# A change to a kernel

A Trainium2 kernel in Tile for eight cores. Each change is traced through the code before it is run; then its result is given, and at the end why.

## The inputs

From the reference program:

~~~python
kernel_name = 'mk_prb_d2_jaxref_r4_18b752'
~~~

The reference program's inputs, by name, type and shape, before any split over the cores:

~~~text
L0_attn_x: bfloat16 [8, 512, 256]
L0_attn_W_DKV: bfloat16 [256, 64]
L0_attn_W_UK: bfloat16 [64, 256]
L0_attn_W_UV: bfloat16 [64, 256]
L0_attn_W_UQ: bfloat16 [256, 256]
L0_attn_W_O: bfloat16 [256, 256]
L0_ffn_w1_w: bfloat16 [1024, 256]
L0_ffn_w1_s: bfloat16 [1024]
L0_ffn_w2_w: bfloat16 [1024, 256]
L0_ffn_w2_s: bfloat16 [1024]
L0_ffn_h1_w: bfloat16 [1024, 1024]
L0_ffn_h1_s: bfloat16 [1024]
L0_ffn_h2_w: bfloat16 [1024, 1024]
L0_ffn_h2_s: bfloat16 [1024]
L0_ffn_w3_w: bfloat16 [256, 1024]
L0_ffn_w3_s: bfloat16 [256]
L1_attn_Wqkv: bfloat16 [768, 256]
L1_attn_Wout: bfloat16 [256, 256]
L1_attn_Wpos: bfloat16 [16, 4]
L1_attn_coeffs: bfloat16 [4, 101]
L1_ffn_controller: bfloat16 [256, 16, 4]
L1_ffn_f1: bfloat16 [256, 16, 4, 64]
L1_ffn_f2: bfloat16 [16, 4, 64, 256]
L1_ffn_bias: bfloat16 [16, 4, 64]
~~~

## The kernel

This version passes the check below.

~~~python
import numpy as np
import ml_dtypes
import concourse.bass as bass
import concourse.tile as tile
from concourse import mybir
from concourse.replica_groups import get_cc_xor_peer_info
BF = mybir.dt.bfloat16
F32 = mybir.dt.float32
I32 = mybir.dt.int32
A = mybir.ActivationFunctionType
OP = mybir.AluOpType
AX = mybir.AxisListType
_SHIFT = 20.0
_SUM_MIN = 1e-25
_SUM_MAX = 1e30
_BIAS_MAX = 15.0
_BATCH = ("core_a", "core_b", "hbm")
def input_shard_spec():
    return {"L0_attn_x": (_BATCH, None, None)}
def _const_bf16():
    c = np.zeros((128, 128 + 128 + 1024 + 32), np.float32)
    p = np.arange(128)
    c[:, 0:128] = np.eye(128)
    c[:, 128:256] = (np.arange(128)[None, :] >= p[:, None])
    u = np.abs(np.arange(1024) - 511).astype(np.float32)
    idx = np.round((u / np.float32(511)) * np.float32(127))
    idx = np.clip(idx, 0, 127)
    c[:, 256:288] = (p[:, None] // 16 == np.arange(32)[None, :])
    c[:, 288:1312] = np.maximum(idx[None, :] - p[:, None], 0) * (p[:, None] < 101)
    return c.astype(ml_dtypes.bfloat16)
def _const_f32():
    p = np.arange(128)
    c = np.zeros((128, 18), np.float32)
    c[:, 0] = (p // 16) % 2 == 0
    c[:, 1] = (p // 16) % 2 == 1
    c[:, 2:18] = np.linspace(0.0, 1e-6, 16, dtype=np.float32)[None, :]
    return c
def kernel(tc: tile.TileContext, ins: dict, outs: list) -> None:
    nc = tc.nc
    out = outs[0]
    cb_d = nc.inline_tensor(_const_bf16(), name="cb_const")
    cf_d = nc.inline_tensor(_const_f32(), name="cf_const")
    b_scr = nc.dram_tensor("b_scr", [16, 1024], F32)
    e_scr = nc.dram_tensor("e_scr", [16, 1024], BF)
    i_scr = nc.dram_tensor("i_scr", [32, 64, 256], BF)
    with (
        tc.sbuf_pool(name="wts", bufs=1) as wp,
        tc.sbuf_pool(name="act", bufs=1) as ap,
        tc.sbuf_pool(name="rot", bufs=4) as rp,
        tc.psum_pool(name="psc", bufs=2) as psc,
        tc.psum_pool(name="pctx", bufs=1) as pctx,
        tc.psum_pool(name="pmm", bufs=3) as pmm,
    ):
        with tc.block(schedule_with_timeline_sim=True):
            def load2(name, d, cols, eng=nc.sync):
                t = wp.tile([128, 2, cols], BF, name=name)
                eng.dma_start(t[:], d.rearrange("(a p) c -> p a c", p=128))
                return t
            def loadT(name, d, rows_, cols):
                t = wp.tile([128, cols // 128, rows_], BF, name=name)
                nc.sync.dma_start_transpose(t[:], d)
                return t
            warm = rp.tile([128, 512], BF, name="warm", tag="P", bufs=6)
            nc.vector.memset(warm[:], 0.0)
            wps = pmm.tile([128, 512], F32, name="mm", tag="mm")
            for _ in range(19):
                nc.tensor.matmul(wps[:], warm[:, 0:128], warm[:], start=True, stop=True)
            x_sb = ap.tile([128, 4, 256], BF, name="x_sb")
            nc.sync.dma_start(x_sb[:], ins["L0_attn_x"][:, :, :].rearrange("o (t p) d -> p (o t) d", p=128))
            ca = wp.tile([128, 288], BF, name="ca")
            nc.scalar.dma_start(ca[:], cb_d[:, 0:288])
            ident, causal, blk = ca[:, 0:128], ca[:, 128:256], ca[:, 256:288]
            cf = wp.tile([128, 18], F32, name="cf")
            nc.scalar.dma_start(cf[:], cf_d[:, :])
            maskE, maskO = cf[:, 0:1], cf[:, 1:2]
            wdkv = load2("wdkv", ins["L0_attn_W_DKV"][:, :], 64, nc.scalar)
            wuq = load2("wuq", ins["L0_attn_W_UQ"][:, :], 256, nc.scalar)
            wuk = wp.tile([64, 256], BF, name="wuk")
            nc.scalar.dma_start(wuk[:], ins["L0_attn_W_UK"][:, :])
            wuv = wp.tile([64, 256], BF, name="wuv")
            nc.scalar.dma_start(wuv[:], ins["L0_attn_W_UV"][:, :])
            w1T = loadT("w1T", ins["L0_ffn_w1_w"][:, :], 1024, 256)
            w2T = loadT("w2T", ins["L0_ffn_w2_w"][:, :], 1024, 256)
            rows = wp.tile([64, 128], BF, name="rows")
            for i, k in enumerate(("L0_ffn_w1_s", "L0_ffn_w2_s", "L0_ffn_h1_s", "L0_ffn_h2_s")):
                nc.gpsimd.dma_start(rows[8 * i : 8 * i + 8, :], ins[k][:].rearrange("(m p) -> m p", p=128))
            nc.gpsimd.dma_start(
                rows[32:64, :], ins["L1_ffn_bias"][:, :, :].rearrange("e s f -> (e s f)").rearrange("(m p) -> m p", p=128)
            )
            coef = wp.tile([4, 101], BF, name="coef")
            nc.gpsimd.dma_start(coef[:], ins["L1_attn_coeffs"][:, :])
            wposT = wp.tile([4, 16], BF, name="wposT")
            nc.gpsimd.dma_start(wposT[:], ins["L1_attn_Wpos"][:, :].rearrange("h f -> f h"), allow_slow_non_contiguous=True)
            w3s = wp.tile([128, 256], BF, name="w3s")
            nc.gpsimd.dma_start(w3s[:], ins["L0_ffn_w3_s"][:].partition_broadcast(128))
            h1T = loadT("h1T", ins["L0_ffn_h1_w"][:, :], 1024, 1024)
            cm = wp.tile([128, 1024], BF, name="cm")
            nc.sync.dma_start(cm[:], cb_d[:, 288:1312])
            h2T = loadT("h2T", ins["L0_ffn_h2_w"][:, :], 1024, 1024)
            w3T = loadT("w3T", ins["L0_ffn_w3_w"][:, :], 256, 1024)
            wo = load2("wo", ins["L0_attn_W_O"][:, :], 256)
            wqkvT = loadT("wqkvT", ins["L1_attn_Wqkv"][:, :], 768, 256)
            woutT = loadT("woutT", ins["L1_attn_Wout"][:, :], 256, 256)
            ctrl = wp.tile([128, 2, 2, 64], BF, name="ctrl")
            for i in range(2):
                nc.sync.dma_start(
                    ctrl[:, :, i, :], ins["L1_ffn_controller"][:, :, :].rearrange("d e s -> d (e s)").rearrange("(a p) c -> p a c", p=128)
                )
            def mmt(shape, dt=F32):
                return pmm.tile(shape, dt, name="mm", tag="mm")
            nh = ap.tile([128, 4], F32, name="nh")
            nc.gpsimd.memset(nh[:], -0.5)
            def transpose4(src, dst, flipped=None):
                for c in range(2):
                    ps = mmt([128, 512], BF)
                    for t in range(4):
                        nc.tensor.transpose(ps[:, 128 * t : 128 * t + 128], src[:, t, 128 * c : 128 * c + 128], ident)
                    nc.vector.tensor_copy(dst[:, c, :], ps[:])
                    if flipped is not None:
                        nc.vector.tensor_copy(
                            flipped[:, c, :].rearrange("p (t k) -> p t k", t=4),
                            ps[:].rearrange("p (t k) -> p t k", t=4)[:, :, ::-1],
                        )
            rec = ap.tile([128, 128], F32, name="rec")
            cnt = ap.tile([128, 2], BF, name="cnt")
            def count_safe(layer):
                r = rec[:, 64 * layer : 64 * layer + 64]
                ok = rp.tile([128, 64], F32, name="ok", tag="ok", bufs=2)
                nc.vector.tensor_scalar(ok[:], r, 1.0 / _SUM_MAX, None, OP.is_ge)
                nc.vector.scalar_tensor_tensor(
                    ok[:], r, 1.0 / _SUM_MIN, ok[:], OP.is_le, OP.mult, accum_out=cnt[:, layer : layer + 1]
                )
            def unsafe_flag():
                ps = mmt([1, 1])
                nc.tensor.matmul(ps[:], cnt[:, 0:1], ones[:], start=True, stop=False)
                nc.tensor.matmul(ps[:], b_ok[:], ones[0:16, :], start=False, stop=False)
                nc.tensor.matmul(ps[:], cnt[:, 1:2], ones[:], start=False, stop=True)
                flag = ap.tile([1, 1], I32, name="flag")
                nc.vector.tensor_scalar(flag[:], ps[:], 2 * 8192 + 16 - 0.5, None, OP.is_lt)
                return flag
            def safe_attention(qT, keys, v_sb, ctx, causal_layer):
                band = wp.tile([128, 896], F32, name="band", tag="w1T")
                if causal_layer:
                    nc.gpsimd.memset(band[:, 0:384], 0.0)
                    nc.gpsimd.memset(band[:, 384:896], -1e30)
                    nc.vector.tensor_tensor(band[:, 384:512], causal, ident, OP.subtract)
                    nc.vector.tensor_scalar(band[:, 384:512], band[:, 384:512], -1e30, None, OP.mult)
                with tc.For_i(0, 4, 1) as qt:
                    qx = rp.tile([128, 2, 128], BF, name="qx", tag="t2", bufs=2)
                    nc.vector.tensor_copy(qx[:], qT[:, :, bass.ds(qt * 128, 128)])
                    for h in range(16):
                        c = h // 8
                        rows_, kx = keys(h)
                        if not causal_layer:
                            band = wp.tile([128, 896], F32, name="band", tag="w1T")
                            nc.sync.dma_start(band[:], bass.AP(b_scr, 1024 * h, [[1, 128], [1, 896]]))
                        sps = psc.tile([128, 2, 512], F32, name="sps", tag="sps")
                        nc.tensor.matmul(sps[:, 0, :], qx[rows_, c, :], kx, start=True, stop=True)
                        lgt = rp.tile([128, 512], F32, name="lgt", tag="th", bufs=2)
                        if causal_layer:
                            nc.vector.scalar_tensor_tensor(
                                lgt[:], sps[:, 0, :], 0.25, band[:, bass.ds(384 - qt * 128, 512)], OP.mult, OP.add
                            )
                        else:
                            for kt in range(4):
                                k_ = slice(128 * kt, 128 * kt + 128)
                                nc.vector.scalar_tensor_tensor(
                                    lgt[:, k_], sps[:, 0, k_], 0.25, band[:, bass.ds(384 - 128 * kt + qt * 128, 128)], OP.mult, OP.add
                                )
                        st = rp.tile([128, 4], F32, name="sst", tag="sst")
                        nc.vector.tensor_reduce(st[:, 0:1], lgt[:], AX.X, OP.max)
                        nc.vector.tensor_scalar(st[:, 1:2], st[:, 0:1], -1.0, None, OP.mult)
                        P = rp.tile([128, 512], BF, name="P", tag="P", bufs=6)
                        nc.scalar.activation(P[:], lgt[:], A.Exp, bias=st[:, 1:2], accum_out=st[:, 2:3])
                        nc.vector.reciprocal(st[:, 3:4], st[:, 2:3])
                        tps = mmt([128, 512], BF)
                        for kt in range(4):
                            nc.tensor.transpose(tps[:, 128 * kt : 128 * kt + 128], P[:, 128 * kt : 128 * kt + 128], ident)
                        PT = rp.tile([128, 512], BF, name="PT", tag="P", bufs=6)
                        nc.vector.tensor_copy(PT[:], tps[:])
                        ops = mmt([128, 16])
                        for kt in range(4):
                            nc.tensor.matmul(
                                ops[:], PT[:, 128 * kt : 128 * kt + 128], v_sb[:, kt, h, 0:16], start=kt == 0, stop=kt == 3
                            )
                        nc.vector.tensor_scalar(
                            ctx[:, bass.ds(qt, 1), 16 * h : 16 * h + 16].rearrange("p a d -> p (a d)"), ops[:], st[:, 3:4], None, OP.mult
                        )
            eps = wp.tile([128, 1], F32, name="eps")
            nc.gpsimd.memset(eps[:], 1e-5)
            shift = wp.tile([128, 1], F32, name="shift")
            nc.gpsimd.memset(shift[:], -_SHIFT)
            ones = wp.tile([128, 1], BF, name="ones")
            nc.gpsimd.memset(ones[:], 1.0)
            blkf = ap.tile([128, 8], F32, name="blkf")
            nc.vector.tensor_copy(blkf[:], blk[:, 0:8])
            sc = wp.tile([128, 64], F32, name="sc")
            ps = mmt([128, 64], BF)
            nc.tensor.transpose(ps[:], rows[:], ident[0:64, 0:64])
            nc.vector.tensor_copy(sc[:], ps[:])
            w1h = wp.tile([128, 8], F32, name="w1h")
            nc.vector.tensor_scalar(w1h[:], sc[:, 0:8], 0.5, None, OP.mult)
            s12 = wp.tile([128, 8], F32, name="s12")
            nc.vector.tensor_tensor(s12[:], w1h[:], sc[:, 8:16], OP.mult)
            h1s, h2s, ebias = sc[:, 16:24], sc[:, 24:32], sc[:, 32:64]
            xn0 = ap.tile([128, 4, 256], BF, name="xn0")
            xn0T = ap.tile([128, 2, 512], BF, name="xn0T")
            st0 = ap.tile([128, 4, 6], F32, name="st0")
            mv0 = ap.tile([128, 4, 2], F32, name="mv0")
            rs0 = ap.tile([128, 4], F32, name="rs0")
            for i in range(2):
                for t in (2 * i, 2 * i + 1):
                    nc.vector.bn_stats(st0[:, t, :], x_sb[:, t, :])
                    nc.vector.bn_aggr(mv0[:, t, :], st0[:, t, :])
                pair = rs0[:, 2 * i : 2 * i + 2]
                nc.scalar.activation(pair, mv0[:, 2 * i : 2 * i + 2, 1], A.Sqrt, bias=eps[:])
                nc.vector.reciprocal(pair, pair)
                for t, eng in ((2 * i, nc.vector), (2 * i + 1, nc.gpsimd)):
                    eng.tensor_scalar(xn0[:, t, :], x_sb[:, t, :], mv0[:, t, 0:1], rs0[:, t : t + 1], OP.subtract, OP.mult)
                tp = mmt([128, 2, 256], BF)
                for c in range(2):
                    for t in range(2):
                        nc.tensor.transpose(tp[:, c, 128 * t : 128 * t + 128], xn0[:, 2 * i + t, 128 * c : 128 * c + 128], ident)
                cp = nc.scalar.copy if i else nc.vector.tensor_copy
                cp(xn0T[:, :, 256 * i : 256 * i + 256], tp[:])
            qT = ap.tile([128, 2, 512], BF, name="qT", bufs=2)
            kE = ap.tile([128, 2, 512], BF, name="kE")
            kO = ap.tile([128, 2, 512], BF, name="kO")
            v_sb = ap.tile([128, 4, 16, 17], BF, name="v_sb", bufs=2)
            nc.gpsimd.memset(v_sb[:, :, :, 16:17], 1.0)
            ckvT = ap.tile([64, 512], BF, name="ckvT")
            ps = mmt([64, 512])
            for a in range(2):
                nc.tensor.matmul(ps[:], wdkv[:, a, :], xn0T[:, a, :], start=a == 0, stop=a == 1)
            nc.vector.tensor_copy(ckvT[:], ps[:])
            def qk0(c):
                ps = mmt([128, 512])
                for a in range(2):
                    nc.tensor.matmul(ps[:], wuq[:, a, 128 * c : 128 * c + 128], xn0T[:, a, :], start=a == 0, stop=a == 1)
                nc.scalar.copy(qT[:, c, :], ps[:])
                ps = mmt([128, 512])
                nc.tensor.matmul(ps[:], wuk[:, 128 * c : 128 * c + 128], ckvT[:], start=True, stop=True)
                nc.scalar.activation(kE[:, c, :], ps[:], A.Copy, scale=maskE)
                nc.vector.tensor_scalar(kO[:, c, :], ps[:], maskO, None, OP.mult)
            qk0(0)
            for t in range(2):
                ps = mmt([128, 2, 256])
                for i in range(2):
                    tt = 2 * t + i
                    nc.tensor.matmul(ps[:, i, :], ckvT[:, 128 * tt : 128 * tt + 128], wuv[:], start=True, stop=True)
                nc.vector.tensor_copy(v_sb[:, 2 * t : 2 * t + 2, :, 0:16], ps[:].rearrange("p t (h d) -> p t h d", h=16))
            ctx = ap.tile([128, 4, 256], BF, name="ctx", bufs=2)
            def score(dst, qT, kx, rows_, c, kt, q0, W):
                nc.tensor.matmul(
                    dst, kx[rows_, c, 128 * kt : 128 * kt + 128], qT[rows_, c, q0 : q0 + W], start=True, stop=True
                )
            def keys0(h):
                r = 32 * (h % 8 // 2)
                return slice(r, r + 32), (kO if h % 2 else kE)[r : r + 32, h // 8, :]
            def pv(cps, P, v_sb, kt, q0, heads, g, qts, first, last):
                for n, i in enumerate(heads):
                    for qt in qts:
                        nc.tensor.matmul(
                            cps[:, qt, i, :],
                            P(n)[:, 128 * qt - q0 : 128 * qt - q0 + 128],
                            v_sb[:, kt, 4 * g + i, :],
                            start=first and n == 0 and qt == qts[0],
                            stop=last and n == len(heads) - 1 and qt == qts[-1],
                            skip_group_check=True,
                        )
            def scores4(qT, kE, kO, g, kt, q0, W):
                sps = psc.tile([128, 2, 2, 256], F32, name="sps", tag="sps")
                for par, kx in enumerate((kE, kO)):
                    for j in range(2):
                        r = 64 * (g % 2) + 32 * j
                        score(sps[:, j, par, 0:W], qT, kx, slice(r, r + 32), g // 2, kt, q0, W)
                P = rp.tile([128, 2, 2, 256], BF, name="P", tag="P", bufs=6)
                e = nc.scalar.activation(P[:, :, :, 0:W], sps[:, :, :, 0:W], A.Exp, bias=shift[:], scale=0.25)
                return P, e
            def scores2(qT, kx, g, kt, q0, W):
                sps = psc.tile([128, 2, 512], F32, name="sps", tag="sps")
                for j in range(2):
                    r = 64 * (g % 2) + 32 * j
                    score(sps[:, j, 0:W], qT, kx, slice(r, r + 32), g // 2, kt, q0, W)
                P = rp.tile([128, 2, 512], BF, name="P", tag="P", bufs=6)
                e = nc.scalar.activation(P[:, :, 0:W], sps[:, :, 0:W], A.Exp, bias=shift[:], scale=0.25)
                return P, e
            def behind(ins, other):
                tc.add_manual_dep(
                    ins.ins,
                    other.ins.name,
                    mybir.DependencyInfo(mybir.DependencyClass.NoSync, mybir.DependencyReason.DATA),
                    reason="order on the engine",
                )
            def finish_group(cps, g, rec, ctx):
                rg = rec[:, 16 * g : 16 * g + 16].rearrange("p (t r) -> p t r", t=4)
                nc.vector.reciprocal(rg, cps[:, :, :, 16])
                nc.vector.tensor_tensor(
                    ctx[:, :, 64 * g : 64 * g + 64].rearrange("p t (r d) -> p t r d", r=4),
                    cps[:, :, :, 0:16],
                    rg.unsqueeze(3).to_broadcast([128, 4, 4, 16]),
                    OP.mult,
                )
            state = {}
            def l0_front(g, kt):
                W = 512 - 128 * kt
                q0 = 128 * kt
                out_ = []
                if W <= 256:
                    P, e = scores4(qT, kE, kO, g, kt, q0, W)
                    diag = P[:, :, :, 0:128].rearrange("p j k q -> p (j k) q")
                    nc.vector.tensor_tensor(diag, diag, causal.unsqueeze(1).to_broadcast([128, 4, 128]), OP.mult)
                    out_.append((lambda n: P[:, n // 2, n % 2, :], range(4)))
                else:
                    for par, kx in enumerate((kE, kO)):
                        P, e = scores2(qT, kx, g, kt, q0, W)
                        diag = P[:, :, 0:128]
                        nc.vector.tensor_tensor(diag, diag, causal.unsqueeze(1).to_broadcast([128, 2, 128]), OP.mult)
                        out_.append((lambda n, P=P: P[:, n, :], (par, 2 + par)))
                state["exp"] = e
                return out_
            def l0_back(g, kt, parts):
                if kt == 0:
                    state["cps"] = pctx.tile([128, 4, 4, 17], F32, name="cps", tag="cps")
                for n, (P, heads) in enumerate(parts):
                    pv(state["cps"], P, v_sb, kt, 128 * kt, heads, g, range(kt, 4), kt == 0 and n == 0, kt == 3)
                if kt == 3:
                    finish_group(state["cps"], g, rec[:, 0:64], ctx)
            hT = ap.tile([128, 8, 512], BF, name="hT")
            u1 = ap.tile([128, 8, 512], BF, name="u1")
            g1 = u1
            g2 = ap.tile([128, 8, 512], BF, name="g2", tag="hT")
            def ffn_in(m):
                if m % 2:
                    pair = psc.tile([128, 2, 512], F32, name="sps", tag="sps")
                    pa, pb = pair[:, 0, :], pair[:, 1, :]
                else:
                    pa, pb = mmt([128, 512])[:], mmt([128, 512])[:]
                for w, p_ in ((w1T, pa), (w2T, pb)):
                    for a in range(2):
                        nc.tensor.matmul(p_, w[:, a, 128 * m : 128 * m + 128], xn0T[:, a, :], start=a == 0, stop=a == 1)
                th = rp.tile([128, 512], F32, name="th", tag="th", bufs=2)
                nc.scalar.activation(th[:], pa, A.Tanh, scale=w1h[:, m : m + 1])
                t2 = rp.tile([128, 512], F32, name="t2", tag="t2", bufs=2)
                nc.vector.scalar_tensor_tensor(t2[:], th[:], 1.0, pa, OP.add, OP.mult)
                nc.vector.scalar_tensor_tensor(hT[:, m, :], pb, s12[:, m : m + 1], t2[:], OP.mult, OP.mult)
            def ffn_h1(m):
                ps = mmt([128, 512])
                for a in range(8):
                    nc.tensor.matmul(ps[:], h1T[:, a, 128 * m : 128 * m + 128], hT[:, a, :], start=a == 0, stop=a == 7)
                nc.vector.tensor_scalar(u1[:, m, :], ps[:], h1s[:, m : m + 1], None, OP.mult)
            b_ok = wp.tile([16, 1], BF, name="b_ok")
            E = wp.tile([128, 16, 896], BF, name="E")
            At = wp.tile([101, 16], BF, name="At")
            e_sb = ap.tile([16, 1024], BF, name="e_sb", tag="xn1F")
            def bias_rows(i):
                psb = mmt([16, 512])
                nc.tensor.matmul(psb[:], At[:], cm[0:101, 512 * i : 512 * i + 512], start=True, stop=True)
                return psb
            def position_bias():
                psA = mmt([101, 16])
                nc.tensor.matmul(psA[:], coef[:], wposT[:], start=True, stop=True)
                nc.vector.tensor_scalar(At[:], psA[:], 1.0 / 127.0, None, OP.mult)
                lim = wp.tile([16, 2], F32, name="lim")
                for i in range(2):
                    ps = bias_rows(i)
                    e_ = e_sb[:, 512 * i : 512 * i + 512]
                    nc.vector.tensor_reduce(lim[:, i : i + 1], ps[:], AX.X, OP.max, apply_absolute_value=True)
                    nc.scalar.activation(e_, ps[:], A.Exp)
                nc.vector.tensor_scalar(lim[:, 1:2], lim[:, 1:2], _BIAS_MAX, None, OP.is_le)
                nc.vector.scalar_tensor_tensor(b_ok[:], lim[:, 0:1], _BIAS_MAX, lim[:, 1:2], OP.is_le, OP.mult)
                nc.sync.dma_start(e_scr[:, :], e_sb[:])
                nc.sync.dma_start(E[:], bass.AP(e_scr, 0, [[1, 128], [1024, 16], [1, 896]]))
            def store_bias():
                b_sb = ap.tile([16, 1024], F32, name="b_sb", tag="x1")
                for i in range(2):
                    nc.vector.tensor_copy(b_sb[:, 512 * i : 512 * i + 512], bias_rows(i)[:])
                nc.sync.dma_start(b_scr[:, :], b_sb[:])
            def load_f1(tag):
                t = wp.tile([128, 2, 4096], BF, name="f1", tag=tag)
                nc.sync.dma_start(
                    t[:], ins["L1_ffn_f1"][:, :, :, :].rearrange("d e s f -> d (e s f)").rearrange("(a p) c -> p a c", p=128)
                )
                return t
            f2 = wp.tile([128, 32, 256], BF, name="f2")
            nc.sync.dma_start(
                f2[:], ins["L1_ffn_f2"][:, :, :, :].rearrange("e s f d -> (e s f) d").rearrange("(a p) d -> p a d", p=128)
            )
            w3x = w3T
            nc.gpsimd.tensor_tensor(w3x[:], w3T[:], w3s[:].unsqueeze(1).to_broadcast([128, 8, 256]), OP.mult)
            quads = [(g, kt) for g in range(4) for kt in range(4)]
            parts = {}
            for m in range(8):
                ffn_in(m)
                if m == 1:
                    parts[0] = l0_front(*quads[0])
                if m == 3:
                    qk0(1)
                if m == 5:
                    parts[1] = l0_front(*quads[1])
                    l0_back(*quads[0], parts[0])
            for i in range(2, 17):
                if i < 16:
                    parts[i] = l0_front(*quads[i])
                l0_back(*quads[i - 1], parts[i - 1])
                if i >= 4 and i % 2 == 0:
                    ffn_h1(i // 2 - 2)
                if i == 4:
                    position_bias()
            ffn_h1(7)
            for m in range(4):
                gelu = nc.scalar.activation(g1[:, 2 * m : 2 * m + 2, :], u1[:, 2 * m : 2 * m + 2, :], A.Gelu)
                behind(gelu, state["exp"])
            count_safe(0)
            def turn_ctx(ctx):
                ctxT = ap.tile([128, 2, 512], BF, name="ctxT")
                transpose4(ctx, ctxT)
                return ctxT
            def ffn_h2(hf, ms):
                cols = slice(256 * hf, 256 * hf + 256)
                for m in ms:
                    ps = mmt([128, 256])
                    for a in range(8):
                        nc.tensor.matmul(ps[:], h2T[:, a, 128 * m : 128 * m + 128], g1[:, a, cols], start=a == 0, stop=a == 7)
                    state["gelu"] = nc.scalar.activation(g2[:, m, cols], ps[:], A.Gelu, scale=h2s[:, m : m + 1])
            class Layer1:
                def __init__(self, ctxT):
                    self.ctxT = ctxT
                    self.x1 = ap.tile([128, 4, 256], F32, name="x1")
                    self.xn1 = ap.tile([128, 4, 256], BF, name="xn1")
                    self.xn1T = ap.tile([128, 2, 512], BF, name="xn1T", tag="xn0T")
                    self.xn1F = ap.tile([128, 2, 512], BF, name="xn1F", tag="xn1F")
                    self.st = ap.tile([128, 4, 6], F32, name="st1")
                    self.mv = ap.tile([128, 4, 2], F32, name="mv1")
                    self.rs = ap.tile([128, 4], F32, name="rs1")
                    self.qT = ap.tile([128, 2, 512], BF, name="qT", bufs=2)
                    self.kM = ap.tile([128, 8, 2, 512], BF, name="kM")
                    self.v = ap.tile([128, 4, 16, 17], BF, name="v_sb", bufs=2)
                    nc.gpsimd.memset(self.v[:, :, :, 16:17], 1.0)
                    self.ctx = ap.tile([128, 4, 256], BF, name="ctx", bufs=2)
                    self.lg = ap.tile([128, 32, 16], F32, name="lg")
                    self.mx = ap.tile([128, 32], F32, name="mx")
                    self.perm = ap.tile([128, 512], BF, name="perm")
                    self.permT = ap.tile([128, 4, 64], BF, name="permT")
                    self.R = wp.tile([128, 4, 8, 64], BF, name="R", tag="w1T")
                    self.S = wp.tile([128, 4, 4, 128], BF, name="S", tag="w2T")
                    nc.gpsimd.memset(self.S[:], 0.0)
                    self.selT = None
                def norm(self, hf):
                    x1, xn1, st, mv, rs = self.x1, self.xn1, self.st, self.mv, self.rs
                    for i in range(2):
                        t = 2 * hf + i
                        ts_ = slice(128 * t, 128 * t + 128)
                        ps = mmt([128, 256])
                        for c in range(2):
                            nc.tensor.matmul(ps[:], self.ctxT[:, c, ts_], wo[:, c, :], start=c == 0, stop=False)
                        for a in range(8):
                            nc.tensor.matmul(ps[:], g2[:, a, ts_], w3x[:, a, :], start=False, stop=a == 7)
                        nc.vector.tensor_tensor(x1[:, t, :], ps[:], x_sb[:, t, :], OP.add)
                        nc.vector.bn_stats(st[:, t, :], x1[:, t, :])
                        nc.vector.bn_aggr(mv[:, t, :], st[:, t, :])
                        nc.vector.tensor_scalar(rs[:, t : t + 1], mv[:, t, 1:2], 1e-5, None, OP.add)
                        nc.gpsimd.tensor_tensor(rs[:, t : t + 1], rs[:, t : t + 1], nh[:, 0:1], OP.pow)
                        nc.vector.tensor_scalar(
                            xn1[:, t, :], x1[:, t, :], mv[:, t, 0:1], rs[:, t : t + 1], OP.subtract, OP.mult
                        )
                def turn(self, hf):
                    for i in range(2):
                        t = 2 * hf + i
                        ts_ = slice(128 * t, 128 * t + 128)
                        tp = mmt([128, 2, 128], BF)
                        for c in range(2):
                            nc.tensor.transpose(tp[:, c, :], self.xn1[:, t, 128 * c : 128 * c + 128], ident)
                        nc.scalar.copy(self.xn1T[:, :, ts_], tp[:])
                        nc.vector.tensor_copy(self.xn1F[:, :, ts_], tp[:, :, ::-1])
                def keys(self, h):
                    return slice(0, 128), self.kM[:, h % 8, h // 8, :]
                def qkv(self, hf):
                    cols = slice(256 * hf, 256 * hf + 256)
                    for c in range(2):
                        ps = mmt([128, 2, 256])
                        for which in (1, 0):
                            o = 256 * which + 128 * c
                            for a in range(2):
                                nc.tensor.matmul(
                                    ps[:, which, :],
                                    wqkvT[:, a, o : o + 128],
                                    self.xn1T[:, a, cols],
                                    start=a == 0,
                                    stop=a == 1,
                                )
                        kT = rp.tile([128, 256], BF, name="kT", tag="kT", bufs=2)
                        nc.vector.tensor_copy(
                            kT[:].rearrange("p (t k) -> p t k", t=2), ps[:, 1, :].rearrange("p (t k) -> p t k", t=2)[:, :, ::-1]
                        )
                        for m in range(8):
                            if m < 4:
                                nc.vector.tensor_scalar(self.kM[:, m, c, cols], kT[:], blkf[:, m : m + 1], None, OP.mult)
                            else:
                                nc.gpsimd.tensor_scalar(self.kM[:, m, c, cols], kT[:], blkf[:, m : m + 1], 0.0, OP.mult, OP.add)
                        nc.scalar.copy(self.qT[:, c, cols], ps[:, 0, :])
                    ps = mmt([128, 2, 256])
                    for i in range(2):
                        t = 2 * hf + i
                        for a in range(2):
                            nc.tensor.matmul(
                                ps[:, i, :], self.xn1F[:, a, 128 * t : 128 * t + 128], wqkvT[:, a, 512:768], start=a == 0, stop=a == 1
                            )
                    nc.vector.tensor_copy(
                        self.v[:, 2 * hf : 2 * hf + 2, :, 0:16], ps[:].rearrange("p t (h d) -> p t h d", h=16)
                    )
                def choose(self, hf):
                    gs = slice(16 * hf, 16 * hf + 16)
                    lg, mx, perm, permT, R, S = self.lg, self.mx, self.perm, self.permT, self.R, self.S
                    ps = mmt([128, 256])
                    for a in range(2):
                        nc.tensor.matmul(
                            ps[:], ctrl[:, a, :, :].rearrange("p i e -> p (i e)"), self.xn1T[:, a, 256 * hf : 256 * hf + 256], start=a == 0, stop=a == 1
                        )
                    nc.vector.tensor_tensor(
                        lg[:, gs, :],
                        ps[:].rearrange("e (g t) -> e g t", t=16),
                        cf[:, 2:18].unsqueeze(1).to_broadcast([128, 16, 16]),
                        OP.add,
                    )
                    nc.vector.tensor_reduce(mx[:, gs], lg[:, gs, :], AX.X, OP.max)
                    nc.vector.tensor_tensor(
                        perm[:, 256 * hf : 256 * hf + 256].rearrange("e (g t) -> e g t", t=16),
                        lg[:, gs, :],
                        mx[:, gs].unsqueeze(2).to_broadcast([128, 16, 16]),
                        OP.is_equal,
                    )
                    t2_ = slice(2 * hf, 2 * hf + 2)
                    psP = mmt([128, 2, 64], BF)
                    for i in range(2):
                        t = 2 * hf + i
                        nc.tensor.transpose(psP[:, i, :], perm[0:64, 128 * t : 128 * t + 128], ident[0:64, 0:64])
                    nc.vector.tensor_copy(permT[:, t2_, :], psP[:])
                    for gp in range(2):
                        half = slice(64 * gp, 64 * gp + 64)
                        blocks = S[half, t2_, :, :]
                        nc.vector.tensor_copy(
                            bass.AP(blocks.tensor, blocks.offset + 16 * gp, [blocks.ap[0], blocks.ap[1], [160, 4], [1, 16]]),
                            perm[half, 256 * hf : 256 * hf + 256].rearrange("p (t q i) -> p t q i", t=2, q=4)[
                                :, :, :, 16 * gp : 16 * gp + 16
                            ],
                        )
                    for g in range(8):
                        eng = nc.vector if hf else nc.gpsimd
                        eng.tensor_scalar(R[:, t2_, g, :], permT[:, t2_, :], blkf[:, g : g + 1], 0.0, OP.mult, OP.add)
                def gather(self, t, c):
                    if self.selT is None:
                        self.selT = ap.tile([128, 2, 64, 32], BF, name="selT", tag="u1")
                    ps = mmt([128, 8, 64])
                    nc.tensor.matmul(ps[:], self.xn1[:, t, 128 * c : 128 * c + 128], self.R[:, t, :, :], start=True, stop=True)
                    cp = nc.scalar.copy if c else nc.vector.tensor_copy
                    cp(self.selT[:, c, :, 8 * t : 8 * t + 8], ps[:].rearrange("p g e -> p e g"))
                def experts_in(self, b, q):
                    if b == 0 and q == 0:
                        self.innerT = ap.tile([128, 32, 32], BF, name="innerT")
                    if q == 0:
                        self.pin = mmt([128, 16, 32])
                    ps = self.pin
                    for pr in range(4 * q, 4 * q + 4):
                        for half in range(2):
                            es = 2 * (16 * b + pr) + half
                            for a in range(2):
                                nc.tensor.matmul(
                                    ps[64 * half : 64 * half + 64, pr, :],
                                    self.f1[:, a, 64 * es : 64 * es + 64],
                                    self.selT[:, a, es, :],
                                    start=a == 0,
                                    stop=a == 1,
                                )
                    if q == 3:
                        tmp = rp.tile([128, 16, 32], BF, name="itmp", tag="itmp", bufs=2)
                        nc.vector.tensor_tensor(
                            tmp[:], ps[:], ebias[:, 16 * b : 16 * b + 16].unsqueeze(2).to_broadcast([128, 16, 32]), OP.add
                        )
                        nc.vector.tensor_scalar(self.innerT[:, 16 * b : 16 * b + 16, :], tmp[:], 0.0, None, OP.max)
                def experts_out(self, cp):
                    if cp == 0:
                        self.inter = ap.tile([128, 8, 2, 256], BF, name="inter", tag="u1")
                    inter = self.inter
                    if cp >= 0:
                        pst = [mmt([128, 2, 256]) for _ in range(2)]
                        for c2 in range(2):
                            for j in range(4):
                                for half in range(2):
                                    pr = 4 * (2 * cp + c2) + j
                                    nc.tensor.matmul(
                                        pst[half][32 * j : 32 * j + 32, c2, :],
                                        self.innerT[64 * half : 64 * half + 64, pr, :],
                                        f2[64 * half : 64 * half + 64, pr, :],
                                        start=True,
                                        stop=True,
                                        skip_group_check=True,
                                    )
                        for half in range(2):
                            nc.vector.tensor_copy(inter[:, 2 * cp : 2 * cp + 2, half, :], pst[half][:])
                    if cp == 0:
                        self.inter2 = wp.tile([128, 16, 256], BF, name="inter2")
                    iv = i_scr[:, :, :].rearrange("g (c j h) d -> j g c h d", c=8, j=4)
                    c2_ = slice(2 * cp, 2 * cp + 2)
                    for j in range(4):
                        nc.sync.dma_start(iv[j, :, c2_], inter[32 * j : 32 * j + 32, c2_, :, :])
                    for gp in range(2):
                        p0 = 64 * gp + 16 * cp
                        nc.sync.dma_start(
                            self.inter2[p0 : p0 + 16, :, :],
                            i_scr[:, :, :].rearrange("(n a) e d -> a e n d", a=2)[gp, 16 * cp : 16 * cp + 16],
                        )
                def moe_steps(self):
                    for hf in range(2):
                        for t in (2 * hf, 2 * hf + 1):
                            for c in range(2):
                                yield lambda t=t, c=c: self.gather(t, c)
                    for b in range(2):
                        for q in range(4):
                            yield lambda b=b, q=q: self.experts_in(b, q)
                    for cp in range(4):
                        yield lambda cp=cp: self.experts_out(cp)
                    yield from self.scatter_steps()
                def scatter_steps(self):
                    for hf in range(2):
                        for t in (2 * hf, 2 * hf + 1):
                            yield lambda t=t: self.scatter(t)
                        yield lambda hf=hf: self.out_project(0, hf)
                def scatter(self, t):
                    if t == 0:
                        self.ctxT = ap.tile([128, 2, 512], BF, name="ctxT")
                        self.fin = [mmt([128, 2, 256]) for _ in range(2)]
                    for q in range(4):
                        nc.tensor.matmul(
                            self.fin[t // 2][:, t % 2, :],
                            self.S[:, t, q, :],
                            self.inter2[:, 4 * t + q, :],
                            start=t % 2 == 0 and q == 0,
                            stop=False,
                            skip_group_check=True,
                        )
                def out_project(self, c, hf):
                    ps = psc.tile([128, 256], BF, name="sps", tag="sps") if c else mmt([128, 256], BF)
                    for i in range(2):
                        nc.tensor.transpose(
                            ps[:, 128 * i : 128 * i + 128], self.ctx[:, 2 * hf + i, 128 * c : 128 * c + 128], ident
                        )
                    cp = nc.scalar.copy if hf and c else nc.vector.tensor_copy
                    cp(self.ctxT[:, c, 256 * hf : 256 * hf + 256], ps[:])
                    for t in (2 * hf, 2 * hf + 1):
                        nc.tensor.matmul(
                            self.fin[hf][:, t % 2, :],
                            self.ctxT[:, c, 128 * t : 128 * t + 128],
                            woutT[:, c, :],
                            start=False,
                            stop=c == 1 and t % 2 == 1,
                            skip_group_check=True,
                        )
                def result(self, hf):
                    nc.vector.tensor_tensor(
                        res[:, 2 * hf : 2 * hf + 2, :], self.fin[hf][:], self.x1[:, 2 * hf : 2 * hf + 2, :], OP.add
                    )
                def scored(self, dst, g, first, n, kt, q0, W, after=None, eng=nc.vector):
                    sps = psc.tile([128, n, W], F32, name="sps", tag="sps")
                    off = 384 - 128 * kt + q0
                    h0 = 4 * g + first
                    for i in range(n):
                        rows_, kx = self.keys(h0 + i)
                        nc.tensor.matmul(
                            sps[:, i, :], kx[:, 128 * kt : 128 * kt + 128], self.qT[rows_, g // 2, q0 : q0 + W], start=True, stop=True
                        )
                    e = nc.scalar.activation(dst, sps[:], A.Exp, bias=shift[:], scale=0.25)
                    if after is not None:
                        behind(e, after)
                    eng.tensor_tensor(dst, dst, E[:, h0 : h0 + n, off : off + W], OP.mult)
                def early(self, g, kt, after):
                    self.scored(paa[:, g, kt, :, :], g, 0, 4, kt, 0, 256, after)
                def front(self, g, kt, part):
                    if kt < 2:
                        P = rp.tile([128, 4, 256], BF, name="P", tag="P", bufs=6)
                        self.scored(P[:], g, 0, 4, kt, 256, 256)
                    else:
                        P = rp.tile([128, 2, 512], BF, name="P", tag="P", bufs=6)
                        eng = nc.gpsimd if part == 0 and g < 3 else nc.vector
                        self.scored(P[:], g, 2 * part, 2, kt, 0, 512, None, eng)
                    return lambda n: P[:, n, :]
                def back(self, g, kt, part, P):
                    if kt == 0:
                        self.cps = pctx.tile([128, 4, 4, 17], F32, name="cps", tag="cps")
                        for k in range(2):
                            pv(self.cps, lambda n: paa[:, g, k, n, :], self.v, k, 0, range(4), g, range(2), k == 0, False)
                    if kt < 2:
                        pv(self.cps, P, self.v, kt, 256, range(4), g, range(2, 4), False, False)
                    else:
                        pv(self.cps, P, self.v, kt, 0, (2 * part, 2 * part + 1), g, range(4), False, kt == 3 and part == 1)
                    if kt == 3 and part == 1:
                        finish_group(self.cps, g, rec[:, 64:128], self.ctx)
            res = ap.tile([128, 4, 256], BF, name="res", tag="xn0")
            paa = wp.tile([128, 4, 2, 4, 256], BF, name="paa", tag="h1T")
            l1 = Layer1(turn_ctx(ctx))
            ffn_h2(0, range(8))
            l1.norm(0)
            ffn_h2(1, range(4))
            l1.turn(0)
            ffn_h2(1, range(4, 6))
            l1.qkv(0)
            ffn_h2(1, range(6, 8))
            l1.f1 = load_f1("h2T")
            last_gelu = state["gelu"]
            l1.early(0, 0, last_gelu)
            l1.early(0, 1, last_gelu)
            l1.norm(1)
            l1.choose(0)
            l1.turn(1)
            l1.early(1, 0, last_gelu)
            l1.early(1, 1, last_gelu)
            l1.qkv(1)
            l1.choose(1)
            l1.early(2, 0, last_gelu)
            l1.early(2, 1, last_gelu)
            steps = l1.moe_steps()
            for kt in range(2):
                l1.early(3, kt, last_gelu)
                for _ in range(2):
                    next(steps)()
            units = [(g, kt, part) for g in range(4) for kt in range(4) for part in range(1 + kt // 2)]
            many = [0, 1, 1, 1, 1, 0, 1, 1, 2, 1, 2, 1] + [1, 1, 1, 1] + [0] * 3 + [1, 1, 1, 1, 2]
            for i, u in enumerate(units):
                parts[u] = l1.front(*u)
                if i:
                    l1.back(*units[i - 1], parts[units[i - 1]])
                for _ in range(many[i]):
                    step = next(steps, None)
                    if step:
                        step()
            l1.back(*units[-1], parts[units[-1]])
            count_safe(1)
            flag = unsafe_flag()
            for hf in range(2):
                l1.out_project(1, hf)
                l1.result(hf)
            every = wp.tile([128, 4, 8, 256], BF, name="every", tag="h2T")
            for t in range(4):
                for r in range(2):
                    nc.gpsimd.memset(every[:, t, 4 * r : 4 * r + 4, :], 0.0)
        unsafe = nc.values_load(flag[0:1, 0:1], min_val=0, max_val=1)
        with tc.If(unsafe > 0, preferred_fallthrough_block=False):
            ctx_s = ap.tile([128, 4, 256], BF, name="ctx", bufs=2)
            safe_attention(qT, keys0, v_sb, ctx_s, True)
            store_bias()
            again = Layer1(turn_ctx(ctx_s))
            again.f1 = load_f1("h1T")
            for hf in range(2):
                again.norm(hf)
                again.turn(hf)
                again.qkv(hf)
                again.choose(hf)
            steps = list(again.moe_steps())
            for step in steps[:-6]:
                step()
            safe_attention(again.qT, again.keys, again.v, again.ctx, False)
            for step in steps[-6:]:
                step()
            for hf in range(2):
                again.out_project(1, hf)
                again.result(hf)
        lands = [every[:, t, :, :] for t in range(4)]
        with tc.collective(replica_groups=[list(range(8))], shared_outs=[every[:]], sems=4) as cc:
            for arm in tc.SwitchCoreId([mybir.EngineType.Pool]):
                rank = arm.logical % 8
                base = arm.logical - rank
                if rank:
                    to = get_cc_xor_peer_info(arm.logical, rank, node_id_4=arm.node_id_4)
                    for t in range(4):
                        cc.remote_dma(
                            lands[t][:, rank, :],
                            res[:, t, :],
                            remote_sem=cc.sems[t],
                            pid=to.peer_pid,
                            routing_id=to.peer_routing_id,
                            dma_engine_mask=to.peer_dma_mask,
                        )
                else:
                    cc.wait_entry_barrier(synchronizes=[every[:]])
                    total = sum(
                        get_cc_xor_peer_info(base + r, r, node_id_4=arm.node_id_4).peer_dma_mask.bit_count() for r in range(1, 8)
                    )
                    for t in range(4):
                        cc.wait_inc(cc.sems[t], total, acquire=[lands[t]])
        for t in range(4):
            o = out[:, 128 * t : 128 * t + 128, :].rearrange("r p d -> p r d")
            nc.scalar.dma_start(o[:, 0:1, :], res[:, t : t + 1, :])
            nc.sync.dma_start(o[:, 1:8, :], lands[t][:, 1:8, :])
~~~

## The check

Each version is built for the chip and then run in the instruction-level simulator with its race detector on. The run must end, and the outputs must be finite and agree with the reference within bounds. A version can fail by a data race, a semaphore race, a deadlock, NaN or inf, wrong values, a read of memory that it has not written, or a refusal by the build. The simulator fills memory that was never written with NaN and refuses most reads of bytes that still belong to an earlier tile. Tile gives a tile its slot at its first write; tiles of one tag take their slots in the order in which the code first writes them, while other ready work may be reordered; a deadlock over slots is found when the kernel is built.

## Change 1, to the kernel above

~~~diff
--- before.py
+++ after.py
@@ -579,8 +579,8 @@
                         )
                         nc.vector.tensor_scalar(self.innerT[:, 16 * b : 16 * b + 16, :], tmp[:], 0.0, None, OP.max)
                 def experts_out(self, cp):
-                    if cp == 0:
-                        self.inter = ap.tile([128, 8, 2, 256], BF, name="inter", tag="u1")
+                    if cp % 2 == 0:
+                        self.inter = ap.tile([128, 4, 2, 256], BF, name="inter", tag=("inter", "u1")[cp // 2])
                     inter = self.inter
                     if cp >= 0:
                         pst = [mmt([128, 2, 256]) for _ in range(2)]
@@ -597,13 +597,13 @@
                                         skip_group_check=True,
                                     )
                         for half in range(2):
-                            nc.vector.tensor_copy(inter[:, 2 * cp : 2 * cp + 2, half, :], pst[half][:])
+                            nc.vector.tensor_copy(inter[:, 2 * (cp % 2) : 2 * (cp % 2) + 2, half, :], pst[half][:])
                     if cp == 0:
                         self.inter2 = wp.tile([128, 16, 256], BF, name="inter2")
                     iv = i_scr[:, :, :].rearrange("g (c j h) d -> j g c h d", c=8, j=4)
                     c2_ = slice(2 * cp, 2 * cp + 2)
                     for j in range(4):
-                        nc.sync.dma_start(iv[j, :, c2_], inter[32 * j : 32 * j + 32, c2_, :, :])
+                        nc.sync.dma_start(iv[j, :, c2_], inter[32 * j : 32 * j + 32, 2 * (cp % 2) : 2 * (cp % 2) + 2, :, :])
                     for gp in range(2):
                         p0 = 64 * gp + 16 * cp
                         nc.sync.dma_start(
@@ -618,8 +618,8 @@
                     for b in range(2):
                         for q in range(4):
                             yield lambda b=b, q=q: self.experts_in(b, q)
-                    for cp in range(4):
-                        yield lambda cp=cp: self.experts_out(cp)
+                        for cp in (2 * b, 2 * b + 1):
+                            yield lambda cp=cp: self.experts_out(cp)
                     yield from self.scatter_steps()
                 def scatter_steps(self):
                     for hf in range(2):
@@ -724,7 +724,7 @@
                 for _ in range(2):
                     next(steps)()
             units = [(g, kt, part) for g in range(4) for kt in range(4) for part in range(1 + kt // 2)]
-            many = [0, 1, 1, 1, 1, 0, 1, 1, 2, 1, 2, 1] + [1, 1, 1, 1] + [0] * 3 + [1, 1, 1, 1, 2]
+            many = [0, 1, 1, 1, 1, 0, 2, 2, 1, 1, 2, 2, 1, 1] + [0] * 4 + [1] * 6
             for i, u in enumerate(units):
                 parts[u] = l1.front(*u)
                 if i:
~~~

### Trace

1. The diff in order.
   - Hunk 1, `experts_out`: `inter` becomes [128, 4, 2, 256] BF, created at cp 0 and cp 2. Its tag is `("inter", "u1")[cp // 2]`, so pool `ap` gains a tag.
   - Hunk 2: the copy's destination index becomes `2 * (cp % 2)` and the next. The source of the four store DMAs uses the same index; the `i_scr` index `c2_` stays.
   - Hunk 3, `moe_steps`: the loop over cp moves inside the loop over b, so two `experts_out` follow each batch of four `experts_in`.
   - Hunk 4: the list `many` changes, and with it the placing of steps among the 24 units.

2. Hunk 1, tile choice. cp 0 gives `cp // 2` = 0 and tag "inter". cp 1 makes no tile and uses `self.inter` from cp 0. cp 2 gives 1 and tag "u1"; cp 3 reuses that tile. Nothing uses `self.inter` before cp 0. One name with two tags also occurs with "f1" under "h2T" and "h1T".

3. Is there a slot cycle in tag "u1" (one buffer)? The first writes come in this order: `u1` by `ffn_h1`, `selT` by `gather`, then the second `inter` by the copy of cp 2. The last reader of `selT` is `experts_in(1, 3)`, which reads `self.selT[:, a, es, :]`. Under the new order that step is issued before `experts_out(2)`. No `experts_in` depends on the second `inter`, so `selT` can be released and the copy can wait for it. The first `inter` is in its own tag, so cp 0 and cp 1 do not wait for `selT`, which batch 1 still needs. Had the first half been under "u1", batch 1 would be reading a replaced tile; the tuple index prevents this.

4. Does the new tag fit? `inter` takes 4·2·256·2 = 4096 bytes per partition. "u1" stays at 8192, set by `u1` and `selT`. Pools in bytes, each tile rounded up to 32:
   - `wts`: wdkv, wuq, ca, cf, wuk, wuv = 2976; w1T and w2T 8192; rows, coef, wposT, w3s 1024; h1T 16384; cm 2048; h2T 16384; w3T 4096; wo, wqkvT, woutT, ctrl 5632; eps, shift, ones, sc, w1h, s12, b_ok 448; E 28672; At and lim 64; f2 16384; inter2 8192. Sum 110496.
   - `act`: x_sb, nh, rec, cnt, flag, blkf 2688; xn0 and xn0T 4096; st0, mv0, rs0 160; qT twice 4096; kE and kO 4096; v_sb twice 4352; ckvT 1024; ctx twice 4096; hT 8192; u1 8192; xn1F 2048; x1 4096; ctxT and xn1 4096; st1, mv1, rs1 160; kM 16384; lg 2048; mx 128; perm and permT 1536; innerT 2048; the new inter 4096. Sum 77632.
   - `rot`: P 12288; ok 512; t2 4096; th 4096; sst 128; kT 1024; itmp 2048. Sum 24192.
   
   The total is 212320. The Trainium skill's SBUF page puts the usable size on trn2 at about 208 KiB. The margin is about 500 bytes. It fits, though small constants that the builder may keep could eat part of the rest; those are not printed.

5. Hunk 2, indices. cp 0 writes slots 0:2 of tile one, cp 1 slots 2:4; cp 2 and cp 3 do the same in tile two. The copy moves [128, 2, 256] into `inter[:, 2 slots, half, :]`, equal shapes. For the stores, `iv[j, :, c2_]` is [32, 2, 2, 256] and the source `inter[32 * j : 32 * j + 32, 2 slots, :, :]` has the same shape. At cp 3, `c2_` = 6:8 in DRAM and the slots are 2:4 in SBUF. In DRAM e = 8c + 2j + h, so c = 6, 7 fill e 48 to 63. `inter2` at cp 3 loads `16 * cp : 16 * cp + 16` = 48:64, just those rows. At cp 0 the range is 0:16 on both sides. All four slots of each tile are written by both halves before their stores.

6. Hunk 3: does `experts_out(0)` read `innerT` too early? It uses pr = 4·(2·cp + c2) + j: 0 to 7 at cp 0, 8 to 15 at cp 1. `experts_in(0, 3)` writes `self.innerT[:, 16 * b : 16 * b + 16, :]`, which is 0:16. So everything is there. cp 2 reads 16 to 23 and cp 3 reads 24 to 31, written by `experts_in(1, 3)`, now directly before cp 2. `innerT` is still made only at `b == 0 and q == 0`. Writing 16:32 after cp 0 and cp 1 have read 0:16 touches different bytes.

7. PSUM tag "mm" has three banks. pin of batch 0 ends at its `tensor_tensor` at q 3. Then `pst` takes two at cp 0 and two at cp 1; each is freed by its `tensor_copy`. pin of batch 1 is first written next, holds one bank for four steps, and is freed at q 3 before the two of cp 2. While pin is open, the only other code in the loop is `front` and `back`, which use `psc` and `pctx`. No tile of "mm" waits on a later one. The matmuls into `pst` keep their quadrants and their separation by half, so no new row-tile meeting in one bank arises.

8. Hunk 4. The lengths are 14 + 4 + 6 = 24, matching 4·6 units. The sum is 16 + 6 = 22. The generator has 8 + 8 + 4 + 6 = 26 steps, of which 4 run in the loop over `early`, leaving 22. All run.
   - i = 1 to 4: the last four gathers. i = 6, 7: batch 0. i = 8, 9: cp 0 and 1. i = 10, 11: batch 1. i = 12, 13: cp 2 and 3.
   - i = 18 to 23: scatter 0, scatter 1, `out_project(0, 0)`, scatter 2, scatter 3, `out_project(0, 1)`.

9. Is `ctx` ready at i = 20? Columns 0:128 belong to groups 0 and 1. `finish_group` for group 1 comes in the back of unit 11, called at i = 12. The writes precede the read in the code. `scatter(0)` at i = 18 reads `inter2` after all eight loads. `fin` holds two banks from there; `out_project(0, hf)` and `unsafe_flag` share the third, and `out_project(1, hf)` uses `psc`.

10. The guarded branch. `steps[:-6]` must stop before `scatter_steps`, which yields 2·(2 + 1) = 6. The 20 steps before include cp 3, so the cut is still right. `again` makes `selT` in "u1" after the second `inter` of the main path, whose stores are its last readers, and a fresh tile in "inter". `again.f1` under "h1T" follows `paa`, whose last readers are in the loop.

11. The store and load through `i_scr` remain tracked DRAM accesses, with disjoint rows per cp. The DMAs now start earlier on the sync queue; the Trainium skill says order on a queue is not completion, and Tile's dependencies on `i_scr` and `inter2` supply the waits.

12. Weighing. Indices, producers, step count and slot order all close. The riskiest new access is the cp 2 copy into the "u1" slot; it is closed by the loop nesting, which issues `experts_in(1, 3)`, the last reader of `selT`, before it. The one residual doubt is space, with about 500 bytes left by the sum in step 4. The forecast is a pass.

Verdict before the run: it passes the check (chance of passing: 87 in 100).

### Result

The version passed the check.

## Why change 1 passed

A near version deadlocked:

~~~text
concourse.bass_interp.DeadlockException: Deadlock detected!
Tile every_2005 (needed by I-2006, InstMemset from kernel.py::745) is waiting for a slot of tag 'h2T' of pool 'wts' (bufs=1); all of that tag's slots are held by f1_1075.
Tile mm_1554 (needed by I-1556, InstMatmult from kernel.py::591) is waiting for a slot of tag 'mm' (without tag= or offset=, a tile's tag is its name) of pool 'pmm' (bufs=3); all of that tag's slots are held by mm_1512, mm_1513, mm_1553.
Tile inter_1511 (needed by I-1530, InstTensorCopy from kernel.py::600) is waiting for a slot of tag 'u1' of pool 'act' (bufs=1); all of that tag's slots are held by selT_1248.
[cut]
~~~

From that version to this one:

~~~diff
--- before.py
+++ after.py
@@ -580,6 +580,6 @@
                         nc.vector.tensor_scalar(self.innerT[:, 16 * b : 16 * b + 16, :], tmp[:], 0.0, None, OP.max)
                 def experts_out(self, cp):
-                    if cp == 0:
-                        self.inter = ap.tile([128, 8, 2, 256], BF, name="inter", tag="u1")
+                    if cp % 2 == 0:
+                        self.inter = ap.tile([128, 4, 2, 256], BF, name="inter", tag=("inter", "u1")[cp // 2])
                     inter = self.inter
                     if cp >= 0:
@@ -598,5 +598,5 @@
                                     )
                         for half in range(2):
-                            nc.vector.tensor_copy(inter[:, 2 * cp : 2 * cp + 2, half, :], pst[half][:])
+                            nc.vector.tensor_copy(inter[:, 2 * (cp % 2) : 2 * (cp % 2) + 2, half, :], pst[half][:])
                     if cp == 0:
                         self.inter2 = wp.tile([128, 16, 256], BF, name="inter2")
@@ -604,5 +604,5 @@
                     c2_ = slice(2 * cp, 2 * cp + 2)
                     for j in range(4):
-                        nc.sync.dma_start(iv[j, :, c2_], inter[32 * j : 32 * j + 32, c2_, :, :])
+                        nc.sync.dma_start(iv[j, :, c2_], inter[32 * j : 32 * j + 32, 2 * (cp % 2) : 2 * (cp % 2) + 2, :, :])
                     for gp in range(2):
                         p0 = 64 * gp + 16 * cp
~~~

The risky place is the copy in `experts_out(0)`, now issued between the two batches. With `moe_steps` nested, it comes before `experts_in(1, q)`, which still reads `self.selT` from the single slot of tag `u1`. The line that keeps this right is `tag=("inter", "u1")[cp // 2]`. The tile of cp 0 and cp 1 gets its own slot, and only the tile of cp 2 waits for `selT`, after its last reader is issued.

The near version differs only in the tile, its tag and the matching indices. It had `if cp == 0:` with one tile under `u1`. Its message gives the cycle:
- `inter_1511` waits for `u1`, held by `selT_1248`, so the copy I-1530 cannot run.
- `mm_1512` and `mm_1513` (likely the `pst` of cp 0) are not evacuated. `mm_1553` (likely the first of cp 1) holds the third bank, and `mm_1554` waits.
- Batch 1's `pin`, written later under the same tag, gets no bank, so `selT` is never released. `every_2005` waits on `f1_1075` for the same reader.

The rule is in the check's text: a slot is given at first write, and tiles of one tag are first written in code order. The message shows the waits that follow from it. In the kernel before the change, all `experts_in` came before any `experts_out`.

On a chip. No chip run of this version is shown, and a pass in the simulator leaves that open.

The trace in hindsight. The forecast was right, and step 3 decided it: the first `inter` has its own tag, so cp 0 and cp 1 do not wait for `selT`. One sentence of step 3 is false: "batch 1 would be reading a replaced tile". With cp 0 under `u1`, as in the near version, the copy waits for `selT` and the build deadlocks.

Step 7 says `pst` is "freed by its `tensor_copy`" without linking that copy to the `inter` slot, which is how the PSUM banks enter the cycle.

Step 9's "`fin` holds two banks from there" is also false by the rule of the first write: `scatter(0)` at i = 18 writes only the first tile of `fin`, and the second takes its bank at `scatter(2)`, i = 21. The result does not turn on this.

Recounted, step 4's total of 212320 and margin of about 500 bytes, and step 8's 22 and 26, hold. The pass settles the space doubt of step 4, which rested on unprinted constants. It also settles for the simulator step 11's reliance on Tile's tracking of `i_scr`.

To carry over. When a producer and consumer loop is interleaved, check whether any tile first written in the earlier half shares a single-slot tag with a tile that the later half still reads, and whether a PSUM tile's release depends on that write.
